# A change to a kernel

A Trainium2 kernel in Tile for eight cores. Each change is traced through the code before it is run; then its result is given, and at the end why.

## The inputs

From the reference program:

~~~python
kernel_name = 'mk_conv_preact_d1_conv_nchw256_20b66c'
_drawn_inputs = setup_float32
def setup_float32(seed: int = 0):
    np.random.seed(seed)
    _w = jnp.asarray
    def _rec_inputs():
        import jax
        import jax.numpy as jnp
        _gk = jax.random.key(0)
        x = -2.928e-05 + 0.1 * jax.random.normal(jax.random.fold_in(_gk, 1), (4, 256, 64, 64), jnp.float32)
        return x
    x = _rec_inputs()
    def _L0_conv_setup():
        import jax, jax.numpy as jnp
        import numpy as np
        B, C, H, W = (4, 256, 64, 64)
        CI = C // 2
        EPS = 1e-05
        key = jax.random.key(0)
        ks = jax.random.split(key, 3)
        return {'x': jax.random.normal(ks[0], (B, C, H, W), dtype=jnp.float32) * 0.1, 'g_w': jax.random.normal(ks[1], (CI, C), dtype=jnp.float32) * 0.05, 'g_b': jnp.zeros((CI,), dtype=jnp.float32), 'W_w': jax.random.normal(ks[2], (C, CI), dtype=jnp.float32) * 0.05, 'W_b': jnp.zeros((C,), dtype=jnp.float32), 'gamma': jnp.ones((C,), dtype=jnp.float32), 'beta': jnp.zeros((C,), dtype=jnp.float32)}
    _L0_conv_all = _L0_conv_setup()
    _L0_conv_in = {k: v for k, v in _L0_conv_all.items() if k in ('g_w', 'g_b', 'W_w', 'W_b', 'gamma', 'beta', )}
    del _L0_conv_all
    return {
        "x": x,
        "L0_conv_g_w": _L0_conv_in["g_w"],
        "L0_conv_g_b": _L0_conv_in["g_b"],
        "L0_conv_W_w": _L0_conv_in["W_w"],
        "L0_conv_W_b": _L0_conv_in["W_b"],
        "L0_conv_gamma": _L0_conv_in["gamma"],
        "L0_conv_beta": _L0_conv_in["beta"],
    }
def setup_float32(seed=0):
    import zlib
    import numpy as np
    out = dict(_drawn_inputs(seed))
    spreads = {'L0_conv_g_b': (0.0, 0.1),
     'L0_conv_W_b': (0.0, 0.1),
     'L0_conv_gamma': (1.0, 0.2),
     'L0_conv_beta': (0.0, 0.1)}
    factors = {}
    for name, (base, spread) in spreads.items():
        noise = np.random.default_rng([zlib.crc32(name.encode()), seed]).standard_normal(out[name].shape)
        drawn = base * np.exp(spread * noise) if base else spread * noise
        out[name] = jnp.asarray(drawn.astype(out[name].dtype))
    for name, factor in factors.items():
        out[name] = (out[name] * factor).astype(out[name].dtype)
    return out
def setup_inputs():
    return {k: jnp.asarray(v).astype(jnp.bfloat16) for k, v in setup_float32(0).items()}
~~~

## The kernel

This version passes the check below.

~~~python
import numpy as np
import concourse.bass as bass
from concourse import mybir
from concourse.libnrt import get_dma_mask_from_physical, logical_to_physical_core_id, PhysicalAddress
F32 = mybir.dt.float32
BF = mybir.dt.bfloat16
AF = mybir.ActivationFunctionType
ALU = mybir.AluOpType
AX = mybir.AxisListType
PS = bass.MemoryType.PSUM
POOL = mybir.EngineType.Pool
NP = 4096
NTOT = 4 * NP
S_SH, T_SH, N_MID = 46.0, -34.0, 256.0
N_LO, N_HI = 156.0, 386.0
HALF = 0.5 + 2.0 ** -8
CROSS = {0: (4, 6), 1: (5, 7), 2: (4, 6), 3: (5, 7)}
def input_shard_spec():
    return {}
def kernel(tc, ins, outs):
    nc = tc.nc
    x, out = ins["x"], outs[0]
    xv = x.rearrange("b (h p) y w -> p b h (y w)", p=128)
    ov = out.rearrange("b (h p) y w -> p b h (y w)", p=128)
    with tc.tile_pool(name="keep", bufs=1) as kp, tc.tile_pool(name="wk", bufs=2) as wk, \
            tc.tile_pool(name="sm", bufs=4) as sm, \
            tc.tile_pool(name="pf", bufs=2, space=PS) as pf, \
            tc.tile_pool(name="pa", bufs=4, space=PS) as pa:
        def ftile():
            return pf.tile([128, 1024], F32, name="f", tag="f")
        def atile():
            return pa.tile([128, 512], F32, name="acc", tag="acc")
        pid = nc.partition_id()
        batch = pid // 2
        half = pid % 2
        nhalf = (pid + 1) % 2
        xs = kp.tile([128, 2, NP], BF, name="xs")
        chunks = [(0, 512), (512, 512), (1024, 512), (1536, 256), (1792, 256)]
        for c0, w in chunks:
            nc.sync.dma_start(out=xs[:, :, c0:c0 + w], in_=xv[:, bass.ds(batch, 1), :, bass.ds(half * 2048 + c0, w)])
        gwr = kp.tile([128, 256], BF, name="gwr")
        nc.sync.dma_start(out=gwr[:], in_=ins["L0_conv_g_w"][:, :])
        wwr = kp.tile([128, 2, 128], BF, name="wwr")
        nc.sync.dma_start(out=wwr[:], in_=ins["L0_conv_W_w"].rearrange("(h p) c -> p h c", p=128))
        gb2 = kp.tile([128, 2, 2], BF, name="gb2")
        nc.sync.dma_start(out=gb2[:, 0, :], in_=ins["L0_conv_gamma"].rearrange("(h p) -> p h", p=128))
        nc.sync.dma_start(out=gb2[:, 1, :], in_=ins["L0_conv_beta"].rearrange("(h p) -> p h", p=128))
        xr = kp.tile([128, 2, 2, NP], BF, name="xr")
        cs = kp.tile([128, 2, 128], F32, name="cs")
        nc.gpsimd.memset(cs[:, 0], 0.0625)
        nc.gpsimd.memset(cs[:, 1], 1.0)
        cgv = cs[:, 0].rearrange("p (j i) -> p j i", i=8)
        nc.gpsimd.affine_select(cgv, cgv, pattern=[[-8, 16], [0, 8]], compare_op=ALU.is_ge, fill=0.0, base=0, channel_multiplier=1)
        nc.gpsimd.affine_select(cgv, cgv, pattern=[[8, 16], [0, 8]], compare_op=ALU.is_ge, fill=0.0, base=7, channel_multiplier=-1)
        cg = kp.tile([128, 128], BF, name="cg")
        nc.gpsimd.tensor_scalar(cg[:], cs[:, 0], 2.0, None, op0=ALU.mult)
        nc.gpsimd.affine_select(cs[:, 1], cs[:, 1], pattern=[[-1, 128]], compare_op=ALU.is_equal, fill=0.0, base=0, channel_multiplier=1)
        idb = kp.tile([128, 128], BF, name="idb")
        nc.gpsimd.tensor_copy(idb[:], cs[:, 1])
        mhalf = kp.tile([128, 128], BF, name="mhalf")
        nc.gpsimd.memset(mhalf[:], -HALF)
        eps = kp.tile([128, 1], F32, name="eps")
        nc.vector.memset(eps[:], 1e-5)
        oneb = kp.tile([128, 1], BF, name="oneb")
        nc.vector.memset(oneb[:], 1.0)
        mh = kp.tile([128, 8], F32, name="mh")
        nc.vector.memset(mh[:], -0.5)
        wbias = kp.tile([128, 1], F32, name="wbias")
        nc.vector.memset(wbias[:], T_SH - N_MID / 2)
        st = kp.tile([128, 5, 6], F32, name="st")
        sa = kp.tile([128, 6], F32, name="sa")
        nc.vector.memset(sa[:, 5:6], 1e-5)
        p1s = atile()
        warm = ftile()
        def keep_warm(n):
            for _ in range(n):
                nc.tensor.matmul(warm[:, 0:512], cg[:], xs[:, 1, 0:512], start=True, stop=True)
        mv = kp.tile([128, 2, 3], F32, name="mv")
        bm = kp.tile([128, 2], F32, name="bm")
        gwT = kp.tile([128, 2, 128], BF, name="gwT")
        WT = kp.tile([128, 2, 128], BF, name="WT")
        mvall = kp.tile([128, 8, 6], F32, name="mvall")
        nc.gpsimd.memset(mvall[:], 0.0)
        with tc.manual_schedule(engines={mybir.EngineType.PE}):
            for i, (c0, w) in enumerate(chunks):
                nc.vector.bn_stats(st[:, i, :], xs[:, 0, c0:c0 + w])
                junk = wk.tile([128, 512], BF, name="junk", tag="T", bufs=9)
                nc.scalar.activation(junk[:, :w], xs[:, 1, c0:c0 + w], AF.Square, scale=2048.0 ** -0.5, accum_out=sa[:, i:i + 1])
                for c in range(c0, c0 + w, 256):
                    nc.tensor.matmul(p1s[:, 0:256], cg[:], xs[:, 1, c:c + 256], start=(c == 0), stop=(c == 1792))
            junk = wk.tile([128, 512], BF, name="junk", tag="T", bufs=9)
            nc.scalar.activation(junk[:, 0:256], p1s[:, 0:256], AF.Identity, scale=1.0 / 2048, accum_out=mv[:, 1, 0:1])
            nc.vector.bn_aggr(bm[:], st[:].rearrange("p k s -> p (k s)"))
            nc.vector.tensor_reduce(mv[:, 1, 2:3], sa[:], axis=AX.X, op=ALU.add)
            nc.vector.tensor_copy(mv[:, 0, 0:1], bm[:, 0:1])
            nc.vector.tensor_scalar(bm[:, 1:2], bm[:, 1:2], 1e-5, None, op0=ALU.add)
            nc.vector.tensor_scalar(mv[:, :, 1], mv[:, :, 0], -1.0, None, op0=ALU.mult)
            mv_ins = nc.vector.scalar_tensor_tensor(mv[:, 0, 2:3], bm[:, 0:1], bm[:, 0:1], bm[:, 1:2], op0=ALU.mult, op1=ALU.add)
            with tc.issue_after(mv_ins.ins):
                nc.vector.memset(xs[:, 0, 2048::512], 0.0)
            for h in range(2):
                pt = atile()
                ptb = pt[:].bitcast(BF)
                nc.tensor.transpose(ptb[:, :128], gwr[:, h * 128:(h + 1) * 128], idb[:])
                nc.tensor.transpose(ptb[:, 128:256], wwr[:, h, :], idb[:])
                nc.scalar.copy(gwT[:, h, :], ptb[:, :128])
                nc.scalar.copy(WT[:, h, :], ptb[:, 128:256])
            keep_warm(6)
            with tc.collective(replica_groups=[list(range(8))], shared_outs=[mvall[:]], sems=1) as cc:
                cc.remote_dma_broadcast_einops(mvall[:], mv[:].rearrange("p h s -> p (h s)"), remote_sem=cc.sems[0], repeat="R p f -> S p R f")
                cc.wait_inc(cc.sems[0], 16, acquire=[mvall[:]], expected_ns=2000)
            pg = atile()
            for t in range(2):
                nc.tensor.matmul(pg[:, 0:6], cs[:, 0], mvall[:, bass.ds(batch * 2 + t, 1), :].rearrange("p b s -> p (b s)"), start=(t == 0), stop=(t == 1))
            keep_warm(6)
        ab = kp.tile([128, 2, 2], F32, name="ab")
        va = kp.tile([128, 2], F32, name="va")
        nms = kp.tile([128, 2, 2], F32, name="nms")
        nm = nms[:, :, 0]
        pgo = pg[:, 0:6].rearrange("p (h s) -> p h s", h=2)
        nc.vector.tensor_copy(nms[:], pgo[:, :, 1:3])
        for h in range(2):
            nc.vector.scalar_tensor_tensor(va[:, h:h + 1], pgo[:, h, 0:1], nm[:, h:h + 1], nms[:, h, 1:2], op0=ALU.mult, op1=ALU.add)
        nc.gpsimd.tensor_tensor(ab[:, 0, :], va[:], mh[:, 0:2], ALU.pow)
        ab_ins = nc.vector.tensor_tensor(ab[:, 1, :], nm, ab[:, 0, :], ALU.mult)
        for k, (c_even, c_odd) in enumerate(((2048, 512), (2560, 0), (3072, 1536), (3584, 1024))):
            tc.keep_in_program_order(nc.sync.dma_start(
                out=xs[:, :, 2048 + k * 512:2560 + k * 512],
                in_=xv[:, bass.ds(batch, 1), :, bass.ds(nhalf * (c_even - c_odd) + c_odd, 512)]))
        for h in range(2):
            tc.keep_in_program_order(nc.sync.dma_start(out=xr[:, 0, h, :], in_=xv[:, 1, h, :]))
        loads = [(1, h, 0) for h in range(2)]
        for h in range(2):
            tc.keep_in_program_order(nc.sync.dma_start(out=xr[:, 1, h, 2048:4096], in_=xv[:, 2, h, 2048:4096]))
        UP = kp.tile([128, 16384], BF, name="UP")
        u = UP[:, 0:8192].rearrange("p (h n) -> p h n", h=2)
        phr = UP[:, 8192:12288].bitcast(F32)
        nn = kp.tile([128, 16], F32, name="nn")
        wcol = kp.tile([128, 16], F32, name="wcol")
        gk = kp.tile([128, 32, 132], BF, name="gk")
        gkf = gk[:].rearrange("p k c -> p (k c)").bitcast(F32).rearrange("p (k c) -> p k c", c=66)
        rbv = gkf[:, :, 65]
        nc.gpsimd.memset(gk[:, 0:16, 129:130], 0.0)
        def prelude(g):
            u2 = xr[:, 1, :, :]
            if g == 0:
                for k in range(2):
                    sl = slice(k * 512, (k + 1) * 512)
                    for h in range(2):
                        nc.vector.tensor_scalar(u[:, h, sl], xs[:, h, sl], nm[:, h:h + 1], ab[:, 0, h:h + 1], op0=ALU.add, op1=ALU.mult)
                    for h in range(2):
                        if h == 0 and k == 1:
                            nc.vector.tensor_tensor(u2[:, h, sl], u[:, h, sl], u[:, h, sl], ALU.mult)
                        else:
                            nc.scalar.activation(u2[:, h, sl], xs[:, h, sl], AF.Square, scale=ab[:, 0, h:h + 1], bias=ab[:, 1, h:h + 1])
                return
            sl = slice(g * 1024, (g + 1) * 1024)
            for h in range(2):
                nc.gpsimd.tensor_scalar(u[:, h, sl], xs[:, h, sl], nm[:, h:h + 1], ab[:, 0, h:h + 1], op0=ALU.add, op1=ALU.mult)
            if g == 1:
                for h in range(2):
                    nc.gpsimd.tensor_tensor(u2[:, h, sl], u[:, h, sl], u[:, h, sl], ALU.mult)
                nc.gpsimd.tensor_tensor(u2[:, 0, sl], u2[:, 0, sl], u2[:, 1, sl], ALU.add)
        def halves(g):
            return (0, 1) if g == 0 else (0,)
        def norms(g, ks=(0, 8)):
            u2 = xr[:, 1, :, g * 1024:(g + 1) * 1024]
            pn = atile()
            for k in range(*ks):
                for h in halves(g):
                    nc.tensor.matmul(pn[:, k:k + 1], u2[:, h, k * 128:(k + 1) * 128], oneb[:], start=(h == 0), stop=(h == halves(g)[-1]))
            ts = slice(g * 8 + ks[0], g * 8 + ks[1])
            nc.vector.tensor_scalar(rbv[:, ts], pn[:, ks[0]:ks[1]], -HALF, S_SH, op0=ALU.mult, op1=ALU.add)
            nc.vector.tensor_scalar(nn[:, ts], pn[:, ks[0]:ks[1]], N_HI, None, op0=ALU.min)
            nc.scalar.activation(wcol[:, ts], nn[:, ts], AF.Exp, bias=wbias[:], scale=HALF)
            nc.vector.tensor_copy(gk[:, ts, 128:129], wcol[:, ts].unsqueeze(2))
        def shifts(g, ks=(0, 1)):
            u2 = xr[:, 1, :, g * 1024:(g + 1) * 1024]
            for k in ks:
                f = atile()
                for h in halves(g):
                    nc.tensor.matmul(f[:], mhalf[:], u2[:, h, k * 512:(k + 1) * 512], start=(h == 0), stop=(h == halves(g)[-1]))
                (nc.vector.tensor_copy if (g, k) == (0, 0) else nc.scalar.copy)(phr[:, g * 1024 + k * 512:g * 1024 + (k + 1) * 512], f[:])
        def values(g):
            for k4 in range(2):
                f = atile()
                t4 = g * 8 + k4 * 4
                for k in range(4):
                    for h in range(2):
                        nc.tensor.matmul(f[:, k * 128:(k + 1) * 128], u[:, h, (t4 + k) * 128:(t4 + k + 1) * 128], gwT[:, h, :], start=(h == 0), stop=(h == 1))
                nc.vector.tensor_tensor(gk[:, t4:t4 + 4, 0:128], f[:].rearrange("p (k c) -> p k c", k=4),
                                        wcol[:, t4:t4 + 4].unsqueeze(2).broadcast_to([128, 4, 128]), ALU.mult)
        for g in range(2):
            prelude(g)
        psend = kp.tile([128, 16, 129], F32, name="psend")
        precv = kp.tile([128, 16, 129], F32, name="precv")
        yT = kp.tile([128, 4, 512], BF, name="yT")
        ws = kp.tile([128, 62], F32, name="ws")
        wsr = ws[:, 0:60].rearrange("p (h k s) -> p h k s", h=2, s=6)
        wsall = kp.tile([128, 8, 62], F32, name="wsall")
        T = {}
        def qkdiag(j, keys, low, early=False):
            e = wk.tile([128, 10, 128], BF, name="e", tag="e3" if j == 3 else "e", bufs=1 if j == 3 else 8)
            t = wk.tile([128, 10, 128], BF, name="T", bufs=9)
            base = (0, 4, 7, 9)
            for tt in range(2):
                f = ftile()
                fs = wk.tile([128, 2, 512], F32, name="fs", tag="fs")
                for i in range(2):
                    k0 = j * 512 + (tt * 2 + i) * 128
                    for h in range(2):
                        nc.tensor.matmul(f[:, i * 512 + (tt * 2 + i) * 128:(i + 1) * 512], u[:, h, k0:k0 + 128], u[:, h, k0:(j + 1) * 512],
                                         start=(h == 0), stop=(h == 1))
                if early and tt == 0:
                    yield
                for i in range(2):
                    r = tt * 2 + i
                    k0, c0 = j * 512 + r * 128, r * 128
                    fr = f[:, i * 512 + c0:(i + 1) * 512]
                    nc.vector.tensor_tensor(fs[:, i, c0:], fr, phr[:, k0:(j + 1) * 512], ALU.add)
                    nc.scalar.activation(e[:, base[r]:base[r] + 4 - r, :].rearrange("p c n -> p (c n)"), fs[:, i, c0:], AF.Exp, bias=rbv[:, j * 4 + r:j * 4 + r + 1])
                    keys.append((j * 4 + r, lambda q, r=r: e[:, base[r] + q - r, :], tuple(range(r, 4))))
                if tt == 1:
                    nc.sync.dma_start_transpose(out=t[:, 0:9], in_=e[:, 0:9].rearrange("p c n -> p (c n)"))
                yield
            for c in range(1, 4):
                low.append((j * 4 + c, lambda q, c=c: t[:, base[q] + c - q, :], tuple(range(c))))
        def qkb(j, b, keys):
            cj = slice(j * 512, (j + 1) * 512)
            e = wk.tile([128, 4, 512], BF, name="e", bufs=8)
            for tt in range(2):
                f = ftile()
                for i in range(2):
                    k0 = b * 512 + (tt * 2 + i) * 128
                    for h in range(2):
                        nc.tensor.matmul(f[:, i * 512:(i + 1) * 512], u[:, h, k0:k0 + 128], u[:, h, cj], start=(h == 0), stop=(h == 1))
                fs = wk.tile([128, 2, 512], F32, name="fs", tag="fs")
                nc.vector.tensor_tensor(fs[:], f[:].rearrange("p (i n) -> p i n", i=2),
                                        phr[:, cj].unsqueeze(1).broadcast_to([128, 2, 512]), ALU.add)
                for i in range(2):
                    kt = b * 4 + tt * 2 + i
                    nc.scalar.activation(e[:, tt * 2 + i, :], fs[:, i, :], AF.Exp, bias=rbv[:, kt:kt + 1])
                if tt == 0:
                    yield
            t = wk.tile([128, 4, 4, 128], BF, name="T", bufs=9)
            nc.sync.dma_start_transpose(out=t[:].rearrange("p q c r -> p (q c) r"), in_=e[:].rearrange("p t n -> p (t n)"))
            T[(j, b)] = t
            keys += [(b * 4 + t_, lambda q, e=e, t_=t_: e[:, t_, q * 128:(q + 1) * 128], (0, 1, 2, 3)) for t_ in range(4)]
            if (j, b) in ((0, 2), (0, 3)):
                lb, lh, lk = loads.pop(0)
                lsl = slice(lk * 2048, (lk + 1) * 2048)
                tc.keep_in_program_order(nc.sync.dma_start(out=xr[:, lb, lh, lsl], in_=xv[:, lb + 1, lh, lsl]))
            yield
        def mix(gen, *work):
            mm = [w for ws_ in work for w in ws_]
            for n in (len(mm) // 2, len(mm)):
                next(gen)
                while mm and n > 0:
                    mm.pop(0)()
                    n -= 1
            for w in mm:
                w()
            for _ in gen:
                pass
        def tkeys(j, only=None):
            keys = []
            for (a, b), t in T.items():
                if b == j and only in (None, a):
                    keys += [(a * 4 + c, lambda q, t=t, c=c: t[:, q, c, :], (0, 1, 2, 3)) for c in range(4)]
            return keys
        def av(keys, acc, first, last, qs=(0, 1, 2, 3)):
            mm = [(kt, q, lhs) for kt, lhs, kq in keys for q in kq if q in qs]
            calls = []
            for n, (kt, q, lhs) in enumerate(mm):
                start = first and all(m[1] // 2 != q // 2 for m in mm[:n])
                stop = last and all(m[1] // 2 != q // 2 for m in mm[n + 1:])
                calls.append(lambda kt=kt, q=q, lhs=lhs, start=start, stop=stop: nc.tensor.matmul(
                    acc[q // 2][:, (q % 2) * 256:(q % 2) * 256 + 129], lhs(q), gk[:, kt, :129], start=start, stop=stop))
            return calls
        def run(calls):
            for c in calls:
                c()
        def aview(a):
            return a[:].rearrange("p (q c) -> p q c", q=2)[:, :, 0:129]
        stat_no = [0]
        def divide(j, n=4, q0=0, eng=None):
            z = precv[:, j * 4 + q0:j * 4 + q0 + n, :]
            rd = sm.tile([128, 4, 1], F32, name="rd")
            tc.keep_in_program_order(nc.vector.reciprocal(rd[:, :n], z[:, :, 128:129]))
            y = wk.tile([128, 4, 128], BF, name="y", bufs=3)
            if eng is nc.vector:
                nc.vector.tensor_tensor(y[:, :n], z[:, :, 0:128], rd[:, :n].broadcast_to([128, n, 128]), ALU.mult)
            else:
                for q in range(n):
                    nc.scalar.activation(y[:, q, :], z[:, q, 0:128], AF.Copy, scale=rd[:, q, :])
            return y
        def project(j, y, n=4, q0=0, eng=None):
            f = atile()
            fb = f[:].bitcast(BF)
            for q in range(n):
                nc.tensor.transpose(fb[:, q * 128:(q + 1) * 128], y[:, q, :], idb[:])
            yt = yT[:, j, q0 * 128:(q0 + n) * 128]
            (nc.vector.tensor_copy if eng is nc.vector else nc.scalar.copy)(yt, fb[:, 0:n * 128])
        def stats(j, n=4, q0=0):
            yt = yT[:, j, q0 * 128:(q0 + n) * 128]
            f = ftile()
            for h in range(2):
                nc.tensor.matmul(f[:, h * 512:h * 512 + n * 128], WT[:, h, :], yt, start=True, stop=True)
            for h in range(2):
                nc.vector.bn_stats(wsr[:, h, stat_no[0], :], f[:, h * 512:h * 512 + n * 128])
            stat_no[0] += 1
        yall = UP[:].rearrange("p (s r n) -> p s r n", s=4, r=8)
        def arms():
            for arm in tc.SwitchCoreId([POOL], n=128):
                log = arm.logical
                base = log - log % 8
                def to(r):
                    me = logical_to_physical_core_id(log, 0)
                    ph = logical_to_physical_core_id(base + r, 0)
                    pa_ = PhysicalAddress.from_phys(ph)
                    mask = 0xFFFF if ph == me else get_dma_mask_from_physical(me, ph)
                    return dict(pid=pa_.pnc, routing_id=pa_.rid, dma_engine_mask=mask)
                n0 = 0
                for r in range(8):
                    a_, b_ = logical_to_physical_core_id(base + r, 0), logical_to_physical_core_id(base, 0)
                    n0 += 16 if a_ == b_ else bin(get_dma_mask_from_physical(a_, b_)).count("1")
                yield log % 8, to, n0
        PEO = mybir.EngineType.PE
        yp = UP[:, 12288:15384].bitcast(F32).rearrange("p (q c) -> p q c", c=129)
        def new():
            return [atile(), atile()]
        def send(j, acc):
            for i in range(2):
                last = nc.vector.tensor_copy(psend[:, (j - 4) * 4 + 2 * i:(j - 4) * 4 + 2 * i + 2, :], aview(acc[i]))
            return last
        def keep(j, acc):
            for i in range(2):
                nc.scalar.copy(yp[:, j * 4 + 2 * i:j * 4 + 2 * i + 2, :], aview(acc[i]))
        def add(j, acc):
            for i in range(2):
                q = slice(j * 4 + 2 * i, j * 4 + 2 * i + 2)
                nc.vector.tensor_tensor(yp[:, q, :], aview(acc[i]), yp[:, q, :], ALU.add)
        def merge(j):
            q = slice(j * 4, j * 4 + 4)
            nc.vector.tensor_tensor(precv[:, q, :], precv[:, q, :], yp[:, q, :], ALU.add)
        K = {(j, b): [] for j in range(4) for b in list(range(j, 4)) + list(CROSS[j])}
        L = {j: [] for j in range(4)}
        def blk(j, b):
            return qkdiag(j, K[j, j], L[j]) if b == j else qkb(j, b, K[j, b])
        def exchange(c0):
            with tc.collective(replica_groups=[list(range(8))], shared_outs=[precv[:, c0 * 4:c0 * 4 + 8]], sems=1, alternate_barrier_sems=True) as cc:
                (r_ex,) = cc.sems
                for rank, to, n0 in arms():
                    for i in range(2):
                        d, q = (c0 + (i ^ (rank % 2))) * 4, (c0 + i) * 4
                        cc.remote_dma(precv[:, d:d + 4, :], psend[:, q:q + 4, :], remote_sem=r_ex, **to(rank ^ 1))
                    cc.wait_inc(r_ex, 32, acquire=[precv[:, c0 * 4:c0 * 4 + 8]], expected_ns=3500)
        with tc.manual_schedule(engines={PEO}):
            g00 = qkdiag(0, K[0, 0], L[0], early=True)
            next(g00)
            shifts(0, (0,))
            norms(0, (0, 4))
            next(g00)
            norms(0, (4, 8))
            shifts(0, (1,))
            for _ in g00:
                pass
            g01 = blk(0, 1)
            next(g01)
            values(0)
            next(g01)
            acc0 = new()
            mix(blk(1, 1))
            gbf = kp.tile([128, 2, 2], F32, name="gbf")
            tc.keep_in_program_order(nc.gpsimd.tensor_copy(gbf[:], gb2[:]))
            norms(1)
            shifts(1)
            mix(blk(0, 2), av(K[0, 0], acc0, True, False))
            values(1)
            nc.vector.tensor_reduce(ws[:, 60:61], rbv[:, 0:16], axis=AX.X, op=ALU.min)
            nc.vector.tensor_reduce(ws[:, 61:62], rbv[:, 0:16], axis=AX.X, op=ALU.max)
            mix(blk(0, 3), av(K[0, 1], acc0, False, False), av(L[0], acc0, False, False))
            for g in (2, 3):
                prelude(g)
            with tc.collective(replica_groups=[list(range(8))], shared_outs=[gk[:, 16:32]], sems=1, alternate_barrier_sems=True) as cc:
                (r_g,) = cc.sems
                for rank, to, n0 in arms():
                    for i in range(4):
                        d = 16 + 4 * (i ^ (1 - rank % 2))
                        cc.remote_dma(gkf[:, d:d + 4, :], gkf[:, 4 * i:4 * i + 4, :], remote_sem=r_g, **to(rank ^ 1))
                    cc.wait_inc(r_g, 64, acquire=[gk[:, 16:32]], expected_ns=3500)
            mix(blk(1, 2), av(K[0, 2], acc0, False, False))
            mix(blk(1, 3), av(K[0, 3], acc0, False, True))
            keep(0, acc0)
            pga = atile()
            for t in range(2):
                nc.tensor.matmul(pga[:, 0:24].rearrange("p (b s) -> p b s", s=6), cs[:, 0], mvall[:].rearrange("p (b t) s -> p b t s", t=2)[:, :, t, :],
                                 start=(t == 0), stop=(t == 1))
            gst = kp.tile([128, 4, 2, 3], F32, name="gst")
            aball = kp.tile([128, 4, 4], F32, name="aball")
            A1 = kp.tile([128, 4, 2], F32, name="A1")
            nc.scalar.copy(gst[:].rearrange("p b h s -> p (b h s)"), pga[:, 0:24])
            nc.vector.tensor_tensor(A1[:], gst[:, :, :, 0], gst[:, :, :, 1], ALU.mult)
            nc.vector.tensor_tensor(A1[:], A1[:], gst[:, :, :, 2], ALU.add)
            nc.gpsimd.tensor_tensor(aball[:, :, 0:2], A1[:], mh[:].rearrange("p (b h) -> p b h", h=2), ALU.pow)
            nc.vector.tensor_tensor(aball[:, :, 2:4], gst[:, :, :, 1], aball[:, :, 0:2], ALU.mult)
            nc.gpsimd.tensor_scalar(A1[:], aball[:, :, 0:2], 1.0, None, op0=ALU.add)
            tiles = [(b, gg, h) for b in range(4) for gg in range(4) for h in range(2)]
            xr3 = []
            def res(b, gg, h):
                sl = slice(gg * 1024, (gg + 1) * 1024)
                if b == 3:
                    return xr3[2 * h + gg // 2][:, gg % 2 * 1024:gg % 2 * 1024 + 1024]
                return xs[:, h, sl] if b == 0 else xr[:, b - 1, h, sl]
            def residual(b, ts=slice(0, 8)):
                for b_, gg, h in tiles[b * 8:b * 8 + 8][ts]:
                    r = res(b, gg, h)
                    tc.keep_in_program_order(nc.gpsimd.tensor_scalar(r, r, A1[:, b, h:h + 1], aball[:, b, 2 + h:3 + h], op0=ALU.mult, op1=ALU.add))
            acc1 = new()
            mix(blk(2, 2), av(K[1, 1], acc1, True, False), av(tkeys(1, 0), acc1, False, False))
            mix(blk(2, 3), av(K[1, 2], acc1, False, False), av(L[1], acc1, False, False))
            residual(0)
            mix(blk(3, 3), av(K[1, 3], acc1, False, True))
            keep(1, acc1)
            acc2 = new()
            mix(blk(0, 4), av(K[2, 2], acc2, True, False), av(L[2], acc2, False, False))
            mix(blk(2, 4), av(K[2, 3], acc2, False, False), av(tkeys(2, 0), acc2, False, False))
            residual(1)
            mix(blk(1, 5), av(tkeys(2, 1), acc2, False, True))
            keep(2, acc2)
            acc4 = new()
            mix(blk(3, 5), av(tkeys(4, 0), acc4, True, False))
            residual(2)
            mix(blk(0, 6), av(tkeys(4, 2), acc4, False, True))
            send(4, acc4)
            acc5 = new()
            mix(blk(2, 6), av(tkeys(5, 1), acc5, True, False))
            mix(blk(1, 7), av(tkeys(5, 3), acc5, False, True))
            send(5, acc5)
        exchange(0)
        with tc.manual_schedule(engines={PEO}):
            accb = new()
            mix(blk(3, 7), av(K[0, 4], accb, True, False), av(K[0, 6], accb, False, True))
            add(0, accb)
            acc6 = new()
            run(av(tkeys(6, 0), acc6, True, False))
            run(av(tkeys(6, 2), acc6, False, True))
            send(6, acc6)
            for i in range(4):
                t_ = wk.tile([128, 2048], BF, name="xr3", tag="e" if i > 1 else "fs", bufs=8 if i > 1 else 2)
                if i < 2:
                    tc.keep_in_program_order(nc.sync.dma_start(out=t_[:], in_=xv[:, 3, i // 2, i % 2 * 2048:i % 2 * 2048 + 2048]))
                xr3.append(t_)
        tc.keep_in_program_order(nc.gpsimd.memset(wsall[:], 0.0))
        with tc.manual_schedule(engines={PEO}):
            sdum = sm.tile([128, 1], F32, name="sdum")
            nc.scalar.activation(sdum[:], K[3, 7][3][1](3)[:, 0:1], AF.Sqrt)
            acc1 = new()
            run(av(K[1, 5], acc1, True, False))
            run(av(K[1, 7], acc1, False, True))
            add(1, acc1)
            nc.gpsimd.tensor_scalar(precv[:, 0:8, 128:129], precv[:, 0:8, 128:129], 1e-37, None, op0=ALU.max)
            merge(0)
            y0 = divide(0)
            merge(1)
            y1 = divide(1)
            accb = new()
            run(av(K[2, 4], accb, True, False))
            run(av(K[2, 6], accb, False, True))
            add(2, accb)
            acc7 = new()
            run(av(tkeys(7, 1), acc7, True, False))
            acc3 = new()
            own3 = [K[3, 3], tkeys(3, 0), tkeys(3, 1), tkeys(3, 2), L[3], K[3, 5], K[3, 7]]
            c01 = [c for i, k in enumerate(own3) for c in av(k, acc3, i == 0, i == 6, qs=(0, 1))]
            c23 = [c for i, k in enumerate(own3) for c in av(k, acc3, i == 0, i == 6, qs=(2, 3))]
            run(c01[:24])
            run(av(tkeys(7, 3), acc7, False, True))
            send(7, acc7)
            project(0, y0)
            run(c01[24:36])
            stats(0)
        exchange(2)
        tc.keep_in_program_order(nc.gpsimd.tensor_scalar(precv[:, 8:16, 128:129], precv[:, 8:16, 128:129], 1e-37, None, op0=ALU.max))
        for i in (2, 3):
            tc.keep_in_program_order(nc.gpsimd.memset(xr3[i][:, 0:1], 0.0))
            tc.keep_in_program_order(nc.sync.dma_start(out=xr3[i][:], in_=xv[:, 3, i // 2, i % 2 * 2048:i % 2 * 2048 + 2048]))
        with tc.manual_schedule(engines={PEO, mybir.EngineType.DVE, mybir.EngineType.Activation}):
            def total(q0, part):
                q = slice(q0, q0 + 2)
                nc.vector.tensor_tensor(precv[:, q, :], part, precv[:, q, :], ALU.add)
            project(1, y1)
            run(c01[36:])
            stats(1)
            merge(2)
            y2 = divide(2)
            run(c23[:24])
            total(12, aview(acc3[0]))
            y3a = divide(3, 2, 0)
            project(2, y2, eng=nc.scalar)
            run(c23[24:36])
            stats(2)
            project(3, y3a, 2, 0, nc.vector)
            run(c23[36:])
            total(14, aview(acc3[1]))
            y3b = divide(3, 2, 2, nc.vector)
            stats(3, 2, 0)
            project(3, y3b, 2, 2, nc.scalar)
            stats(3, 2, 2)
            warm = ftile()
            keep_warm(8)
        with tc.collective(replica_groups=[list(range(8))], shared_outs=[UP[:], wsall[:]], sems=2, alternate_barrier_sems=True) as cc:
            r_y, r_m = cc.sems
            for slots in ((0, 1), (2,)):
                for rank, to, n0 in arms():
                    for s in slots:
                        cc.remote_dma(yall[:, s, rank, :], yT[:, s, :], remote_sem=r_y, **to(0))
            for rank, to, n0 in arms():
                cc.remote_dma(yall[:, 3, rank, :], yT[:, 3, :], remote_sem=r_y, **to(0))
                cc.remote_dma(wsall[:, rank, :], ws[:], remote_sem=r_m, **to(0))
                if rank == 0:
                    cc.wait_inc(r_m, n0, acquire=[wsall[:]], expected_ns=1500)
                    cc.wait_inc(r_y, 4 * n0, acquire=[UP[:]], expected_ns=1800)
        SRC = {0: (0, 0), 1: (0, 1), 2: (1, 0), 3: (1, 1)}
        KIND = "HDHCBCBABCBPCBABCPBCABCPBCBABCAB"
        with tc.If(pid == 0):
            mw = kp.tile([128, 2, 2], F32, name="mw")
            for h in range(2):
                nc.vector.bn_aggr(mw[:, h, :], wsall[:, :, h * 30:(h + 1) * 30])
            sd = kp.tile([128, 2], F32, name="sd")
            sc = kp.tile([128, 2], F32, name="sc")
            dg = kp.tile([128, 2, 128], BF, name="dg")
            tb = kp.tile([128, 2], F32, name="tb")
            Ws = kp.tile([128, 2, 128], BF, name="Ws")
            def coefficients():
                nc.scalar.activation(sd[:], mw[:, :, 1], AF.Sqrt, bias=eps[:])
                nc.vector.reciprocal(sc[:], sd[:])
                nc.vector.tensor_tensor(sc[:], sc[:], gbf[:, 0, :], ALU.mult)
                nc.vector.tensor_tensor(tb[:], sc[:], mw[:, :, 0], ALU.mult)
                t_ins = nc.vector.tensor_tensor(tb[:], gbf[:, 1, :], tb[:], ALU.subtract)
                with tc.issue_after(t_ins.ins):
                    for h in range(2):
                        nc.vector.tensor_scalar(dg[:, h, :], cs[:, 1], sc[:, h:h + 1], None, op0=ALU.mult)
                p1 = atile()
                for h in range(2):
                    nc.tensor.matmul(p1[:, h * 128:(h + 1) * 128], wwr[:, h, :], dg[:, h, :], start=True, stop=True)
                nc.scalar.copy(Ws[:], p1[:, 0:256].rearrange("p (h c) -> p h c", h=2))
            first = []
            for b, gg, h in tiles[:3]:
                f = ftile() if len(first) < 2 else None
                fk = [f[:, 0:512], f[:, 512:1024]] if f is not None else [atile()[:], atile()[:]]
                for k in range(2):
                    nc.tensor.matmul(fk[k], WT[:, h, :], yall[:, SRC[gg][1] * 2 + k, 2 * b + SRC[gg][0], :], start=True, stop=True)
                first.append(fk)
            coefficients()
            ok = kp.tile([128, 3], F32, name="ok")
            okb = kp.tile([128, 1], BF, name="okb")
            oki = kp.tile([1, 1], mybir.dt.int32, name="oki")
            stores = []
            def flag():
                tc.keep_in_program_order(nc.vector.tensor_reduce(ok[:, 0:1], wsall[:, :, 60], axis=AX.X, op=ALU.min))
                tc.keep_in_program_order(nc.vector.tensor_reduce(ok[:, 1:2], wsall[:, :, 61], axis=AX.X, op=ALU.max))
                nc.vector.tensor_scalar(ok[:, 0:1], ok[:, 0:1], S_SH - HALF * N_HI, None, op0=ALU.is_ge)
                nc.vector.tensor_scalar(ok[:, 1:2], ok[:, 1:2], S_SH - HALF * N_LO, None, op0=ALU.is_le)
                nc.vector.tensor_tensor(okb[:], ok[:, 0:1], ok[:, 1:2], ALU.mult)
                pk = atile()
                nc.tensor.matmul(pk[0:1, 0:1], okb[:], oneb[:], start=True, stop=True)
                nc.vector.tensor_copy(oki[:], pk[0:1, 0:1])
            for n, (b, gg, h) in enumerate(tiles):
                rr, part = SRC[gg]
                sl = slice(gg * 1024, (gg + 1) * 1024)
                r = res(b, gg, h)
                if 2 <= n < 10:
                    residual(3, slice(n - 2, n - 1))
                if n == 8:
                    flag()
                o = wk.tile([128, 1024], BF, name="o", tag="T", bufs=9)
                kind = KIND[n]
                if kind in "HD":
                    fk = first[n]
                    for k in range(2):
                        k5 = slice(k * 512, (k + 1) * 512)
                        if kind == "H":
                            nc.scalar.activation(o[:, k5], fk[k], AF.Identity, bias=tb[:, h:h + 1], scale=sc[:, h:h + 1])
                        else:
                            nc.vector.tensor_scalar(o[:, k5], fk[k], sc[:, h:h + 1], tb[:, h:h + 1], op0=ALU.mult, op1=ALU.add)
                        (nc.vector if kind == "H" else nc.gpsimd).tensor_tensor(o[:, k5], o[:, k5], r[:, k5], ALU.add)
                        nc.sync.dma_start(out=ov[:, b, h, gg * 1024 + k * 512:gg * 1024 + (k + 1) * 512], in_=o[:, k5])
                    continue
                if kind == "B":
                    for k in range(2):
                        k5 = slice(k * 512, (k + 1) * 512)
                        f = atile()
                        nc.tensor.matmul(f[:], Ws[:, h, :], yall[:, part * 2 + k, 2 * b + rr, :], start=True, stop=True)
                        nc.vector.scalar_tensor_tensor(o[:, k5], f[:], tb[:, h:h + 1], r[:, k5], op0=ALU.add, op1=ALU.add)
                else:
                    f = ftile()
                    for k in range(2):
                        k5 = slice(k * 512, (k + 1) * 512)
                        if kind == "C":
                            nc.tensor.matmul(f[:, k5], idb[:], r[:, k5], start=True, stop=False)
                        nc.tensor.matmul(f[:, k5], (Ws if kind == "C" else WT)[:, h, :],
                                         yall[:, part * 2 + k, 2 * b + rr, :], start=(kind != "C"), stop=True)
                    nc.scalar.activation(o[:], f[:], AF.Identity, bias=tb[:, h:h + 1], scale=1.0 if kind == "C" else sc[:, h:h + 1])
                    if kind != "C":
                        (nc.vector if kind == "A" else nc.gpsimd).tensor_tensor(o[:], o[:], r, ALU.add)
                stores.append((n + (3 if kind == "P" else 0), ov[:, b, h, sl], o))
                for st_ in sorted(stores, key=lambda t: t[0]):
                    if st_[0] <= n or n == 31:
                        nc.sync.dma_start(out=st_[1], in_=st_[2][:])
                        stores.remove(st_)
            n_ok = nc.values_load(oki[0:1, 0:1], min_val=0, max_val=128)
            with tc.If(n_ok < 128):
                xf, uf = xs, xr[:, 0]
                yf = UP[:].rearrange("p (b n) -> p b n", b=4)
                nc.vector.memset(gk[:, :, 128:129], 1.0)
                for b in range(4):
                    nc.sync.dma_start(out=xf[:], in_=xv[:, b])
                    for h in range(2):
                        nc.vector.tensor_scalar(uf[:, h, :], xf[:, h, :], aball[:, b, h:h + 1], aball[:, b, 2 + h:3 + h], op0=ALU.mult, op1=ALU.add)
                    for t in range(32):
                        f = atile()
                        for h in range(2):
                            nc.tensor.matmul(f[:, 0:128], uf[:, h, t * 128:(t + 1) * 128], gwT[:, h, :], start=(h == 0), stop=(h == 1))
                        nc.vector.tensor_copy(gk[:, t, 0:128], f[:, 0:128])
                    with tc.For_i(0, 32, 1) as i:
                        uq = [uf[:, h, bass.ds(i * 128, 128)] for h in range(2)]
                        mx = sm.tile([128, 9], F32, name="mx", bufs=2)
                        for c in range(8):
                            f = ftile()
                            for h in range(2):
                                nc.tensor.matmul(f[:, 0:512], uq[h], uf[:, h, c * 512:(c + 1) * 512], start=(h == 0), stop=(h == 1))
                            nc.vector.tensor_reduce(mx[:, c:c + 1], f[:, 0:512], axis=AX.X, op=ALU.max)
                        nc.vector.tensor_reduce(mx[:, 8:9], mx[:, 0:8], axis=AX.X, op=ALU.max)
                        nc.vector.tensor_scalar(mx[:, 8:9], mx[:, 8:9], -1.0, None, op0=ALU.mult)
                        ya = atile()
                        for c in range(8):
                            f = ftile()
                            for h in range(2):
                                nc.tensor.matmul(f[:, 0:512], uq[h], uf[:, h, c * 512:(c + 1) * 512], start=(h == 0), stop=(h == 1))
                            e = wk.tile([128, 4, 512], BF, name="ef", tag="T", bufs=9)
                            nc.scalar.activation(e[:, 0, :], f[:, 0:512], AF.Exp, bias=mx[:, 8:9])
                            pt = atile()
                            for t in range(4):
                                nc.tensor.transpose(pt[:].bitcast(BF)[:, t * 128:(t + 1) * 128], e[:, 0, t * 128:(t + 1) * 128], idb[:])
                            nc.vector.tensor_copy(e[:, 1, :], pt[:].bitcast(BF)[:, 0:512])
                            for t in range(4):
                                nc.tensor.matmul(ya[:, 0:129], e[:, 1, t * 128:(t + 1) * 128], gk[:, c * 4 + t, 0:129], start=(c + t == 0), stop=(c == 7 and t == 3))
                        rd = sm.tile([128, 4, 1], F32, name="rd")
                        nc.vector.reciprocal(rd[:, 0], ya[:, 128:129])
                        y = wk.tile([128, 4, 128], BF, name="y", bufs=3)
                        nc.vector.tensor_scalar(y[:, 0], ya[:, 0:128], rd[:, 0], None, op0=ALU.mult)
                        pt = atile()
                        nc.tensor.transpose(pt[:].bitcast(BF)[:, 0:128], y[:, 0], idb[:])
                        nc.vector.tensor_copy(yf[:, b, bass.ds(i * 128, 128)], pt[:].bitcast(BF)[:, 0:128])
                sf = wk.tile([128, 2, 32, 6], F32, name="sf", bufs=1)
                for c in range(32):
                    f = ftile()
                    for h in range(2):
                        nc.tensor.matmul(f[:, h * 512:(h + 1) * 512], WT[:, h, :], yf[:, c // 8, (c % 8) * 512:(c % 8 + 1) * 512], start=True, stop=True)
                        nc.vector.bn_stats(sf[:, h, c, :], f[:, h * 512:(h + 1) * 512])
                for h in range(2):
                    nc.vector.bn_aggr(mw[:, h, :], sf[:, h].rearrange("p c s -> p (c s)"))
                coefficients()
                for b in range(4):
                    nc.sync.dma_start(out=xf[:], in_=xv[:, b])
                    for gg in range(4):
                        for h in range(2):
                            sl = slice(gg * 1024, (gg + 1) * 1024)
                            nc.vector.tensor_scalar(xf[:, h, sl], xf[:, h, sl], A1[:, b, h:h + 1], aball[:, b, 2 + h:3 + h], op0=ALU.mult, op1=ALU.add)
                            o = wk.tile([128, 1024], BF, name="o", tag="T", bufs=9)
                            for k in range(2):
                                k5 = slice(gg * 1024 + k * 512, gg * 1024 + (k + 1) * 512)
                                f = atile()
                                nc.tensor.matmul(f[:], Ws[:, h, :], yf[:, b, k5], start=True, stop=True)
                                nc.vector.scalar_tensor_tensor(o[:, k * 512:(k + 1) * 512], f[:], tb[:, h:h + 1], xf[:, h, k5], op0=ALU.add, op1=ALU.add)
                            nc.sync.dma_start(out=ov[:, b, h, sl], in_=o[:])
~~~

## The check

Each version is built for the chip and then run in the instruction-level simulator with its race detector on. The run must end, and the outputs must be finite and agree with the reference within bounds. A version can fail by a data race, a semaphore race, a deadlock, NaN or inf, wrong values, a read of memory that it has not written, or a refusal by the build. The simulator fills memory that was never written with NaN and refuses most reads of bytes that still belong to an earlier tile. Tile gives a tile its slot at its first write; tiles of one tag take their slots in the order in which the code first writes them, while other ready work may be reordered; a deadlock over slots is found when the kernel is built.

## Change 1, to the kernel above

~~~diff
--- before.py
+++ after.py
@@ -326,7 +326,7 @@
                     n0 += 16 if a_ == b_ else bin(get_dma_mask_from_physical(a_, b_)).count("1")
                 yield log % 8, to, n0
         PEO = mybir.EngineType.PE
-        yp = UP[:, 12288:15384].bitcast(F32).rearrange("p (q c) -> p q c", c=129)
+        yp = kp.tile([128, 12, 129], F32, name="yp")
         def new():
             return [atile(), atile()]
         def send(j, acc):
@@ -405,7 +405,7 @@
             nc.gpsimd.tensor_tensor(aball[:, :, 0:2], A1[:], mh[:].rearrange("p (b h) -> p b h", h=2), ALU.pow)
             nc.vector.tensor_tensor(aball[:, :, 2:4], gst[:, :, :, 1], aball[:, :, 0:2], ALU.mult)
             nc.gpsimd.tensor_scalar(A1[:], aball[:, :, 0:2], 1.0, None, op0=ALU.add)
-            tiles = [(b, gg, h) for b in range(4) for gg in range(4) for h in range(2)]
+            tiles = [(b, gg, h) for g0 in range(2) for b in range(4) for gg in (g0, g0 + 2) for h in range(2)]
             xr3 = []
             def res(b, gg, h):
                 sl = slice(gg * 1024, (gg + 1) * 1024)
@@ -413,7 +413,7 @@
                     return xr3[2 * h + gg // 2][:, gg % 2 * 1024:gg % 2 * 1024 + 1024]
                 return xs[:, h, sl] if b == 0 else xr[:, b - 1, h, sl]
             def residual(b, ts=slice(0, 8)):
-                for b_, gg, h in tiles[b * 8:b * 8 + 8][ts]:
+                for _, gg, h in [t for t in tiles if t[0] == b][ts]:
                     r = res(b, gg, h)
                     tc.keep_in_program_order(nc.gpsimd.tensor_scalar(r, r, A1[:, b, h:h + 1], aball[:, b, 2 + h:3 + h], op0=ALU.mult, op1=ALU.add))
             acc1 = new()
@@ -481,6 +481,13 @@
             run(c01[24:36])
             stats(0)
         exchange(2)
+        with tc.collective(replica_groups=[list(range(8))], shared_outs=[UP[:, 0:8192]], sems=1, alternate_barrier_sems=True) as cc:
+            (r_y,) = cc.sems
+            for rank, to, n0 in arms():
+                for j in range(2):
+                    cc.remote_dma(yall[:, j, rank, :], yT[:, j, :], remote_sem=r_y, **to(0))
+                if rank == 0:
+                    cc.wait_inc(r_y, 2 * n0, acquire=[UP[:, 0:8192]], expected_ns=3000)
         tc.keep_in_program_order(nc.gpsimd.tensor_scalar(precv[:, 8:16, 128:129], precv[:, 8:16, 128:129], 1e-37, None, op0=ALU.max))
         for i in (2, 3):
             tc.keep_in_program_order(nc.gpsimd.memset(xr3[i][:, 0:1], 0.0))
@@ -491,36 +498,33 @@
                 nc.vector.tensor_tensor(precv[:, q, :], part, precv[:, q, :], ALU.add)
             project(1, y1)
             run(c01[36:])
+            merge(2)
+            total(12, aview(acc3[0]))
+            y2 = divide(2)
+            y3a = divide(3, 2, 0)
             stats(1)
-            merge(2)
-            y2 = divide(2)
-            run(c23[:24])
-            total(12, aview(acc3[0]))
-            y3a = divide(3, 2, 0)
+            run(c23[:36])
             project(2, y2, eng=nc.scalar)
-            run(c23[24:36])
-            stats(2)
+            run(c23[36:])
             project(3, y3a, 2, 0, nc.vector)
-            run(c23[36:])
             total(14, aview(acc3[1]))
             y3b = divide(3, 2, 2, nc.vector)
+            stats(2)
             stats(3, 2, 0)
             project(3, y3b, 2, 2, nc.scalar)
             stats(3, 2, 2)
             warm = ftile()
             keep_warm(8)
-        with tc.collective(replica_groups=[list(range(8))], shared_outs=[UP[:], wsall[:]], sems=2, alternate_barrier_sems=True) as cc:
+        with tc.collective(replica_groups=[list(range(8))], shared_outs=[UP[:, 8192:16384], wsall[:]], sems=2, alternate_barrier_sems=True) as cc:
             r_y, r_m = cc.sems
-            for slots in ((0, 1), (2,)):
-                for rank, to, n0 in arms():
-                    for s in slots:
-                        cc.remote_dma(yall[:, s, rank, :], yT[:, s, :], remote_sem=r_y, **to(0))
             for rank, to, n0 in arms():
+                cc.remote_dma(yall[:, 2, rank, :], yT[:, 2, :], remote_sem=r_y, **to(0))
+            for rank, to, n0 in arms():
+                cc.remote_dma(wsall[:, rank, :], ws[:], remote_sem=r_m, **to(0))
                 cc.remote_dma(yall[:, 3, rank, :], yT[:, 3, :], remote_sem=r_y, **to(0))
-                cc.remote_dma(wsall[:, rank, :], ws[:], remote_sem=r_m, **to(0))
                 if rank == 0:
                     cc.wait_inc(r_m, n0, acquire=[wsall[:]], expected_ns=1500)
-                    cc.wait_inc(r_y, 4 * n0, acquire=[UP[:]], expected_ns=1800)
+                    cc.wait_inc(r_y, 2 * n0, acquire=[UP[:, 8192:16384]], expected_ns=3000)
         SRC = {0: (0, 0), 1: (0, 1), 2: (1, 0), 3: (1, 1)}
         KIND = "HDHCBCBABCBPCBABCPBCABCPBCBABCAB"
         with tc.If(pid == 0):
~~~

### Trace

1. The diff in order.
   - `yp` changes from `UP[:, 12288:15384]` viewed as F32 to a new kp tile `[128, 12, 129]` F32.
   - `tiles` is reordered so that gg 0 and 2 of every batch come first. `residual` filters by batch instead of slicing.
   - A new collective after `exchange(2)` sends `yT[:, 0]` and `yT[:, 1]` into `UP[:, 0:8192]` of rank 0, with one semaphore and a wait of `2 * n0`.
   - In the last manual schedule, `merge(2)`, `total(12)`, the divides and the stats are moved.
   - The last collective covers `UP[:, 8192:16384]` and `wsall`, and sends only slots 2 and 3.

2. Does the new `yp` fit? It takes 12*129*4 = 6192 bytes, or 6208 when padded to 32. The sum in bytes:
   - Large kp tiles: xs 16384, gwr and wwr 1024, xr 32768, cs 1024, cg/idb/mhalf 768, gwT/WT 1024, UP 32768, gk 8448, psend/precv 16512, yT 4096, wsall 1984, dg/Ws 1024, yp 6208. These make 124032.
   - Small kp tiles, padded: about 1504.
   - wk: T 9*4096 = 36864, e 32768, e3 2560, fs 8192, y 3072, sf 1536. These make 84992.
   - sm: about 384.

   The total is 210912. The Trainium skill's SBUF page gives about 208 KiB usable after the descriptor scratch, which is 212992. About 2080 bytes remain, so it fits, narrowly.

3. Is `yp` written before it is read? `keep(0..2)` writes q 0..11 through `nc.scalar.copy`. `add` reads q of j = 0, 1, 2, and `merge` reads the same. The highest slice end, exclusive, is 2*4+4 = 12, inside the tile. F32 SBUF operands on ScalarE and VectorE are legal. This closes.

4. The `tiles` order. n = 0..3 is (0,0,0), (0,0,1), (0,2,0), (0,2,1); n = 12..15 is batch 3 with gg 0 and 2; n = 16 is (0,1,0); n = 31 is (3,3,1). `SRC[0]` and `SRC[2]` have part 0, so n < 16 reads slots 0 and 1, and n >= 16 reads slots 2 and 3. `first` and the main loop both index `tiles`, so n = 0..2 agree. `residual(3, slice(n - 2, n - 1))` covers eight tiles at n = 2..9, and batch 3 is first used at n = 12. `residual(0..2)` still covers eight tiles each. Every (b, gg, h) appears once. No fault here.

5. The destination of the new collective. `yall[:, j, rank, :]` for j = 0, 1 and rank 0..7 spans columns 0 to 8191, which is `u`. Could a remote write hit `u` while it is being read? The last reads of `u` on a core are the matmuls of `blk(3, 7)`, earlier in the program, and `shared_outs=[UP[:, 0:8192]]` declares the region so that the ready signal follows the local accesses to it. `phr` starts at 8192 and is outside. The count is also right: each of eight senders sends two copies, so the increments sum to `2 * n0`, matching the wait. The destination side closes.

6. The source of the new collective. The lines are
   `for j in range(2):` and `cc.remote_dma(yall[:, j, rank, :], yT[:, j, :], remote_sem=r_y, **to(0))`.
   Who has written `yT[:, 0, :]` and `yT[:, 1, :]` by then? The only writer is `project`, through `yt = yT[:, j, q0 * 128:(q0 + n) * 128]`.
   - j = 0: `project(0, y0)` is in the manual block before `exchange(2)`. All 512 columns are written.
   - j = 1: `project(1, y1)` stands in the manual block opened after the new collective, just before `run(c01[36:])`. Before the collective only `y1 = divide(1)` exists, and that writes a wk tile, not `yT`.

   So when the copy with j = 1 is traced, nothing has written `yT[:, 1, :]`.

7. Could scheduling put `project(1, y1)` ahead of the remote DMA anyway? Tile derives its dependencies from the traced accesses: the earlier read and the later write of `yT[:, 1]` make a write-after-read edge, so `project(1)` waits for the DMA, not the reverse. `nc.scalar.copy` cannot overtake. Could older bytes be there legitimately? `yT` is a `bufs=1` kp tile with its own storage, and no earlier access touches slot 1. Does any later send repair it? In the removed lines `for slots in ((0, 1), (2,))` sent slot 1 after `project(1)`. The new final collective sends only slots 2 and 3. Thus every core copies 512 columns of never-written memory into `UP[:, 4096:8192]` of rank 0, on every schedule.

8. What reads it there. On pid 0, `first` takes `yall[:, SRC[gg][1] * 2 + k, ...]` with k = 1, which is slot 1. The matmul result goes through `tb`, `sc` and the residual to the stores, so what slot 1 holds feeds the output for gg 0 and 2. The statistics in `ws` come from `stats(1)`, which runs after `project(1)` and is correct, so they do not hide it.

9. The reordered manual block. `total(12, aview(acc3[0]))` needs c01 complete: `run(c01[36:])` precedes it. `total(14)` follows `run(c23[36:])`. Tag `y` has three slots: y0, y1, y2; y3a takes y0's slot after `project(0)`, and y3b takes y1's after `project(1)`. ScalarE order is the `project(1)` copy, y2, y3a, then the `project(2)` copy; PE transposes y2 only after `run(c23[:36])`. DVE runs `bn_stats` of `stats(1)` after the two reciprocals, whose inputs do not depend on it. `stat_no` takes 0 to 4 in order, matching 30 values per half. No cycle appears.

10. The last collective. Its waits are `n0` for `r_m` and `2 * n0` for `r_y`, matching one wsall copy and two yT copies per sender. `phr` has its last reader in `blk(3, 7)`. This closes.

11. Weighing. Space, the wait counts, tile order and the reordered block hold. The certain fault is the remote DMA of `yT[:, 1, :]` ahead of its only writer, on all eight cores. It is met at that DMA as a read of never-written memory; if the simulator lets the copy through, the NaN shows up downstream. The forecast is a failure by that read.

Verdict before the run: it reads memory that it has not written, or goes out of bounds (chance of passing: 3 in 100).

### Result

The version read memory that it had not written, or went out of bounds.

~~~text
concourse.bass_interp.WorkerFailure: Worker process crashed during simulation: 1 (exit code 1), 2 (exit code 1), 3 (exit code 1), 4 (exit code 1), 5 (exit code 1), 6 (exit code 1), 7 (exit code 1), 8 (exit code 1)
Worker 1 raised RuntimeError: Attempt to read data for sbuf tensor yT_262 (id: 41) accessed memory that's uninitialized
(The other workers' errors are in this exception's `raised`, and on stderr.)
~~~

## Trying a fix

Step 6 of the trace already found this fault. The message names `yT_262`, the kp tile `yT`; all eight workers crashed, and worker 1's read of uninitialized data fits the `yT[:, 1, :]` copy. `project(1, y1)` must precede the new collective, so that slot 1 can still go early.

~~~diff
--- before.py
+++ after.py
@@ -481,4 +481,5 @@
             run(c01[24:36])
             stats(0)
+            project(1, y1)
         exchange(2)
         with tc.collective(replica_groups=[list(range(8))], shared_outs=[UP[:, 0:8192]], sems=1, alternate_barrier_sems=True) as cc:
@@ -497,5 +498,4 @@
                 q = slice(q0, q0 + 2)
                 nc.vector.tensor_tensor(precv[:, q, :], part, precv[:, q, :], ALU.add)
-            project(1, y1)
             run(c01[36:])
             merge(2)
~~~

Both source slots now have a writer before the sends. `y1` needs only `exchange(0)`, so no wait cycle arises. The accumulator tag holds `acc3[0]` and has slots freed by `accb` and `send(7, acc7)`, so its four slots suffice. `stats(1)` keeps its place and index. The new collective never got through before, so a semaphore race between it and its neighbours could still show; the counts agree, and a pass is more likely. Chance of passing: 79 in 100.

The patched version passed the check.

The run confirms the cure: the message is gone, and the collectives pass with no race; the patched version was not run on a chip. TensorE's order is as in the failing version, and slot 1 still leaves in the new collective, so the early send survives. What it gives up is Pool freedom: work queued behind the new arms, the clamp of `precv` included, waits for slot 1. The forecast's "`y1` needs only `exchange(0)`" is false: `merge(1)` also reads `yp`, filled by `keep(1, acc1)` and `add(1, acc1)`.

## Why change 1 failed

The rule comes from the code's order: Tile orders accesses as they are traced, so a send that reads a slot waits only for writers traced before it. Until the change, slot 1 left in the last collective, behind `project(1, y1)`, and that place protected it.

A chip would be harmed too: stale bytes would go to rank 0, no later send replaces them, and they feed the stored output. Not run on a chip.

The trace in hindsight. The forecast was right. Step 6 decided it, and step 7 closed the escape through reordering.

Step 2 stands on recount: the `y` tile is [128, 4, 128] BF, 1024 bytes, times 3 is 3072, and in sm, `rd` 4*32, `sdum` 4*32 and `mx` 2*64 make 384. The sum 124032 + 1504 + 84992 + 384 is 210912.

The first result shows that the build finished, so space holds. The pass of the patched version bears out steps 3, 4, 5, 9 and 10. The path of step 8 was never run with never-written data.

To carry over. When a send is moved earlier into its own collective, check for each slot it reads that the writer, here `project(j, ...)`, is traced before the send, since a writer traced later is ordered after the read.
